# A change to a kernel

A Trainium2 kernel in raw Bass. Each change is traced through the code before it is run; then its result is given, and at the end why.

## The inputs

The reference program's inputs, by name, type and shape:

~~~text
L0_attn_x: float32 [1, 1024, 256]
L0_attn_Wq: float32 [16, 256, 16]
L0_attn_bq: float32 [16, 16]
L0_attn_Wk: float32 [16, 256, 16]
L0_attn_bk: float32 [16, 16]
L0_attn_Wv: float32 [16, 256, 16]
L0_attn_bv: float32 [16, 16]
L0_attn_Wo: float32 [256, 256]
L0_attn_bo: float32 [256]
L0_ffn_router_w: float32 [32, 256]
L0_ffn_router_b: float32 [32]
L0_ffn_gate_w: float32 [32, 192, 256]
L0_ffn_up_w: float32 [32, 192, 256]
L0_ffn_down_w: float32 [32, 256, 192]
L0_ffn_shared_gate_w: float32 [192, 256]
L0_ffn_shared_up_w: float32 [192, 256]
L0_ffn_shared_down_w: float32 [256, 192]
L1_attn_wq: float32 [256, 256]
L1_attn_wk: float32 [256, 256]
L1_attn_wv: float32 [256, 256]
L1_attn_wo: float32 [256, 256]
L1_ffn_w_norm: float32 [256]
L1_ffn_w_router: float32 [256, 32]
L1_ffn_w_gate: float32 [32, 256, 176]
L1_ffn_w_up: float32 [32, 256, 176]
L1_ffn_w_down: float32 [32, 176, 256]
L1_ffn_sw_gate: float32 [256, 704]
L1_ffn_sw_up: float32 [256, 704]
L1_ffn_sw_down: float32 [704, 256]
L1_ffn_w_shared_gate: float32 [256, 1]
~~~

## The kernel

This version passes the check below. Parts that the changes do not touch are left out, as marked.

~~~python
import numpy as np
import concourse.bass as bass
from concourse import mybir
from contextlib import ExitStack
F32 = mybir.dt.float32
BF16 = mybir.dt.bfloat16
I32 = mybir.dt.int32
U32 = mybir.dt.uint32
ALU = mybir.AluOpType
ACT = mybir.ActivationFunctionType
AX = mybir.AxisListType
P = 128
T = 1024
NT = T // P
D = 256
KD = D // P
H = 16
DH = D // H
HG = 4
NG = H // HG
CH = 512
NC = T // CH
TPC = CH // P
E = 32
K = 4
SCALE = DH ** -0.5
LN_EPS = 1e-5
RMS_EPS = 1e-6
BIG = 1.0e30
SKIP = float(1 << 20)
CAP = 128
PARTS = 3
Q_PARTS = ((0, 3, 0), (3, 3, 1), (6, 1, 2))
K_PARTS = ((0, 3), (3, 3), (6, 1))
NPROD = 7
KQ = NPROD * DH
NSH = 2
KX = KQ + NSH
ONES_AT = KQ // 32 * 32
INTER = (192, 176)
SHARED = (192, 704)
HALF = P // 2
FULL = 1
SFULL = tuple(w // P for w in SHARED)
UPC = 2 * FULL + 1
EW = KD * UPC * P + D
TILES = (64, 32)
E0 = (0, TILES[0])
R0 = (0, TILES[0] // 4)
NR = (E, E + 1)
RING = 4
SLOTS_AT = D
GATES_AT = D + K
TOKEN_AT = D + 2 * K
W = TOKEN_AT + 1
def exp_steps():
    return [(c, b) for c in range(NC) for b in range(TPC * (c + 1))]
STEPS = exp_steps()
NSTEP = len(STEPS)
def max_units():
    units = []
    for i in range(NT):
        if i >= TPC:
            units += [(0, i, hh, 1, 0, CH) for hh in range(HG)]
        w = (i % TPC + 1) * P
        n = {1: 4, 2: 2, 3: 1, 4: 1}[w // P]
        units += [(1, i, hh, n, (i // TPC) * CH, w) for hh in range(0, HG, n)]
    return units
MAX_UNITS = max_units()
NMAX = len(MAX_UNITS)
RB = 3
PB = 3
def schedule():
    out = [("max", 0, u) for u in range(NMAX)] + [("rows", 0, c) for c in range(NC)]
    last = NG * NSTEP
    for st in range(last + 2):
        g, s = divmod(st, NSTEP)
        more = [("max", g + 1, u) for u in range(NMAX)][4 * s:4 * s + 4] if g + 1 < NG else []
        if g + 1 < NG and s == NSTEP - 1:
            more += [("rows", g + 1, c) for c in range(NC)]
        if s == TPC + 3 and g < NG:
            more.append(("turn", NC * g))
        if s == 3 and 0 < g < NG:
            more.append(("turn", NC * g - 1))
        for p in range(2):
            if st < last:
                out.append(("score", st, p))
            out += more[:1]
            more = more[1:]
        if st >= 2:
            out.append(("weigh", st - 2))
        out += more
    return out + [("turn", NC * NG - 1)]
SCHEDULE = schedule()
UNITS = [x for x in SCHEDULE if x[0] in ("max", "rows", "turn")]
UNIT_NO = {x: n for n, x in enumerate(UNITS)}
EMPTIED = [sum(y[0] != "rows" for y in UNITS[:n + 1]) for n in range(len(UNITS))]
ROWS_DONE = [sum(y[0] == "rows" for y in UNITS[:n + 1]) for n in range(len(UNITS))]
DIAGONAL = [b >= TPC * c for c, b in STEPS]
def masked_steps(st):
    g, s = divmod(st, NSTEP)
    return g * sum(DIAGONAL) + sum(DIAGONAL[:s + 1])
NORMS = (("attention0a", TPC), ("attention0b", TPC), ("output0", NT), ("experts0", NT), ("sum0", NT),
         ("attention1", NT), ("output1", NT), ("experts1", NT), ("sum1", NT))
SCALED = {name: n + 1 for n, (name, _) in enumerate(NORMS)}
NORMED = {name: sum(t for _, t in NORMS[:n]) for n, (name, _) in enumerate(NORMS)}
POOL_PARTS = ((0, 1), (1, 0), (1, 1))
class Chain:
    def __init__(self, eng, sem):
        self.eng, self.sem, self.n = eng, sem, 0
    def step(self, ins):
        self.n += 1
        ins.then_inc(self.sem, 1)
    def wait(self, back=0):
        self.eng.wait_ge(self.sem, self.n - back)
    def link(self, ins):
        self.step(ins)
        self.wait()
def build(nc, a, out):
    ctx = ExitStack()
    with ctx:
        sems = {}
        def S(name):
            if name not in sems:
                sems[name] = ctx.enter_context(nc.semaphore(name))
            return sems[name]
        def left(L, m, j, part):
            if (m, j) in POOL_PARTS:
                return S(f"left{part}_pool"), len(POOL_PARTS) * L + POOL_PARTS.index((m, j)) + 1
            return S(f"left{part}_dve"), L + 1
        def take_part(eng, L, m, j, part):
            eng.wait_ge(S(f"parts_p{part}_{L}"), 2 * m + j + 1)
            q = qkf[:, j, m, :]
            eng.tensor_tensor(q if part == 1 else parts[:, j, m, 2, :], q, parts[:, j, m, part - 1, :], ALU.subtract)\
               .then_inc(left(L, m, j, part)[0], 1)
        def sb(name, shape, dt=F32):
            return ctx.enter_context(nc.sbuf_tensor(name, shape, dt))
        qk_parts = [nc.dram_tensor(f"qk_parts{L}", (2, PARTS, DH, H, T), BF16).ap() for L in range(2)]
        slot_rows = [nc.dram_tensor(f"slot_rows{L}", (TILES[L] * P, W), F32).ap() for L in range(2)]
        acc = [[nc.dram_tensor(f"acc{L}_{x}", (T + P, D), F32).ap() for x in range(2)] for L in range(2)]
        xres = sb("xres", [P, NT, D])
        xn = sb("xn", [P, NT, W])
        xT = sb("xT", [P, KD, T])
        hb = sb("hb", [P, NT, D])
        identf = sb("identf", [P, P])
        identb = sb("identb", [P, P], BF16)
        mask_q = sb("mask_q", [P, P], BF16)
        before = sb("before", [P, P], BF16)
        ones = sb("ones", [P, P], BF16)
        stats = sb("stats", [P, NT, 6])
        mv = sb("mv", [P, NT, 2])
        rstd = sb("rstd", [P, NT])
        shift = sb("shift", [P, NT])
        ones_row = sb("ones_row", [1, P])
        msq = sb("msq", [P, NT])
        rs_half = sb("rs_half", [P, NT])
        rs_sq = sb("rs_sq", [P, NT])
        w_qkv = sb("w_qkv", [P, 3, KD, D])
        w_o = sb("w_o", [P, KD, D])
        bias_qk = sb("bias_qk", [P, 2, KD])
        bias_v = sb("bias_v", [P, D])
        bias_o = sb("bias_o", [P, D])
        cos_t = sb("cos_t", [P, T])
        sin_t = sb("sin_t", [P, T])
        V = sb("V", [P, NT, H, 32])
        w_sgu = sb("w_sgu", [P, KD, 2 * SHARED[1]])
        w_sdn = sb("w_sdn", [P, SFULL[1] + 1, D])
        w_rt = sb("w_rt", [P, KD, E + 1])
        b_rt = sb("b_rt", [P, E])
        w_nm = sb("w_nm", [P, D])
        QA = sb("QA", [P, H, T], BF16)
        KA = sb("KA", [P, H, T], BF16)
        X = sb("X", [P, 10240])
        qkf = X[:, 0:4096].rearrange("p (a m t) -> p a m t", a=2, m=KD)
        parts = X[:, 4096:10240].bitcast(BF16).rearrange("p (a m r t) -> p a m r t", a=2, m=KD, r=PARTS)
        probs = X[:, 0:PB * 2048].rearrange("p (n h t) -> p n h t", n=PB, h=HG)
        pv_sb = X[:, PB * 2048:PB * 2048 + 1024].rearrange("p (n t) -> p n t", n=2)
        y = X[:, PB * 2048 + 1024:PB * 2048 + 3072].rearrange("p (t n) -> p t n", t=NT)
        swapped = V[:, :, :, :].rearrange("p a b c -> p (a b c)")[:, 0:2 * T].rearrange("p (a t) -> p a t", a=2)
        by_cos = V[:, :, :, :].rearrange("p a b c -> p (a b c)")[:, 2 * T:4 * T].rearrange("p (a t) -> p a t", a=2)
        rden = sb("rden", [P, 2, TPC, HG])
        mx = sb("mx", [P, 2, NT, HG])
        nb = sb("nb", [P, NT, NSH, HG], BF16)
        mT = sb("mT", [NSH * HG, T], BF16)
        acts = QA[:, :, :].rearrange("p h t -> p (h t)").bitcast(F32)
        KAf = KA[:, :, :].rearrange("p h t -> p (h t)").bitcast(F32)
        rows = X[:, 0:RING * W].rearrange("p (r n) -> p r n", r=RING)
        rowsT = X[:, 1088:1600].rearrange("p (r k n) -> p r k n", r=2, k=KD)
        eact = X[:, 1600:2112].rearrange("p (r n) -> p r n", r=2)
        esilu = X[:, 2112:2624].rearrange("p (r n) -> p r n", r=2)
        erows = X[:, 2624:3136].rearrange("p (r n) -> p r n", r=2)
        ssilu = X[:, 3072:4096].rearrange("p (r n) -> p r n", r=2)
        shout = X[:, 4096:6144].rearrange("p (t n) -> p t n", t=NT)
        sum_odd = X[:, 6144:8192].rearrange("p (t n) -> p t n", t=NT)
        onehot = X[:, 8192:9216].rearrange("p (t k e) -> p t k e", t=NT, k=K)
        prod = X[:, 9216:10240].rearrange("p (t k e) -> p t k e", t=NT, k=K)
        w_ex = KAf[:, 0:RING * EW].rearrange("p (r n) -> p r n", r=RING)
        w_rest = KAf[:, RING * EW:RING * (EW + D)].rearrange("p (r n) -> p r n", r=RING)
        empty = sb("empty", [P, W])
        own_first = sb("own_first", [P, RING])
        pause = sb("pause", [P, RING])
        own = sb("own", [P, RING])
        mine = sb("mine", [P, RING, K])
        egate = sb("egate", [P, RING])
        token = sb("token", [P, RING], I32)
        iota_e = sb("iota_e", [P, E])
        iota_t = sb("iota_t", [1, TILES[0]])
        lt_e = sb("lt_e", [P, E, E], BF16)
        lev = sb("lev", [P, NT])
        lg = sb("lg", [P, NT, E + 1])
        top = sb("top", [P, NT, 8])
        tix = sb("tix", [P, NT, 8], U32)
        tixf = sb("tixf", [P, NT, K])
        picked = sb("picked", [P, NT, E], BF16)
        gate = sb("gate", [P, NT, K])
        gall = sb("gall", [P, NT, E])
        gsum = sb("gsum", [P, NT])
        sgate = sb("sgate", [P, NT])
        cnt = sb("cnt", [P, E])
        ntile = sb("ntile", [P, E])
# ... lines 221 to 229 left out
        ps = ctx.enter_context(nc.psum_tensor("ps", [P, 8, CH], F32))
        block = ctx.enter_context(nc.Block())
        @block.sync
        def _(sp):
# ... lines 234 to 237 left out
            def attention_weights(L):
                sp.dma_start(w_qkv[:, :, :, :], a[f"qkv{L}"].rearrange("a (k p) n -> p a k n", p=P))\
                  .then_inc(S(f"w_qkv{L}"), 16)
            def output_weights(L):
                sp.dma_start(w_o[:, :, :], a[f"wo{L}"].rearrange("(k p) n -> p k n", p=P)).then_inc(S(f"w_o{L}"), 16)
            def row_of(dst, name, sem):
                n = dst.shape[1]
                sp.dma_start(dst[:, :], a[name].rearrange("(o n) -> o n", o=1).broadcast_to([P, n])).then_inc(sem, 16)
            def expert_constants(L):
                n, f = (2 * SFULL[L] + 1) * P, SFULL[L]
                sp.dma_start(w_rt[:, :, 0:NR[L]], a[f"router{L}"].rearrange("(k p) n -> p k n", p=P))\
                  .then_inc(S(f"w_router{L}"), 16)
                sp.dma_start(w_sgu[:, :, 0:n], a[f"sgu{L}"]).then_inc(S(f"w_shared{L}"), 16)
                sp.dma_start(w_sdn[:, 0:f, :], a[f"sdn{L}"][0:f * P, :].rearrange("(c p) n -> p c n", p=P))\
                  .then_inc(S(f"w_shared{L}"), 16)
                sp.dma_start(w_sdn[0:SHARED[L] - f * P, f, :], a[f"sdn{L}"][f * P:SHARED[L], :])\
                  .then_inc(S(f"w_shared{L}"), 16)
            def empty_slots(L, i):
                sp.dma_start(slot_rows[L][i * P:(i + 8) * P, :].rearrange("(t p) d -> p t d", p=P),
                             empty[:, :].rearrange("p (o d) -> p o d", o=1).broadcast_to([P, 8, W]))\
                  .then_inc(S(f"slots_empty{L}"), 16)
            def zero_sums(L):
                sp.dma_start(acc[L][0][T:T + P, :], empty[:, 0:D]).then_inc(S(f"acc_start{L}"), 16)
                sp.dma_start(acc[L][1].rearrange("(t p) d -> p t d", p=P),
                             empty[:, 0:D].rearrange("p (o d) -> p o d", o=1).broadcast_to([P, NT + 1, D]))\
                  .then_inc(S(f"acc_start{L}"), 16)
# ... lines 264 to 266 left out
            for L in range(2):
# ... lines 268 to 270 left out
                for m in range(KD):
                    for part in range(PARTS):
                        for j in range(2):
                            if part < 2:
                                sp.wait_ge(S(f"parts_p{part + 1}_{L}"), 2 * m + j + 1)
                            else:
                                sp.wait_ge(*left(L, m, j, 2))
                            sp.dma_start(qk_parts[L][j, part, :, 8 * m:8 * (m + 1), :].rearrange("d h t -> h d t"),
                                         parts[:, j, m, part, :]).then_inc(S(f"parts_out{L}"), 16)
                    sp.wait_ge(S(f"parts_out{L}"), 16 * 2 * PARTS * (m + 1))
                    if m == 0:
                        sp.wait_ge(S(f"k_ones{L}"), 1)
                    for g in range(2 * m, 2 * m + 2):
                        hs = slice(HG * g, HG * (g + 1))
                        for r, n, part in Q_PARTS:
                            src = qk_parts[L][0, part:part + 1, :, hs, :].rearrange("o d h t -> o d (h t)")
                            sp.dma_start(QA[DH * r:DH * (r + n), hs, :].rearrange("p h t -> p (h t)"),
                                         src.broadcast_to([n, DH, HG * T])).then_inc(S(f"qa_rows{L}_{g}"), 16)
# ... lines 289 to 300 left out
                output_weights(L)
                for g in range(NG):
                    sp.wait_ge(S(f"maxT{L}"), NC * (g + 1))
                    for j in range(NSH):
# ... lines 305 to 314 left out
                def weights_in(r, e):
                    sp.dma_start(w_ex[:, r, :], a[f"ex{L}"][bass.ds(e, 1)].rearrange("o p n -> (o p) n"))\
                      .then_inc(S(f"w_ex_{r}"), 16)
                    sp.dma_start(w_rest[0:rest, r, :], a[f"dn{L}"][bass.ds(e, 1)].rearrange("o p n -> (o p) n"))\
                      .then_inc(S(f"w_rest_{r}"), 16)
                def experts_of(i):
                    if L == 1:
                        return [i + r for r in range(RING)]
                    return [sp.value_load(texp_i[0:1, bass.ds(i + r, 1)], min_val=0, max_val=E - 1)
                            for r in range(RING)]
                sp.wait_ge(S(f"attn_proj{L}"), NT)
# ... lines 326 to 350 left out
        def _(pool):
# ... lines 352 to 383 left out
            for L in range(2):
# ... lines 385 to 389 left out
                for m in range(KD):
                    if L == 1:
                        if m == 0:
                            pool.wait_ge(S("rope"), 32)
                        for j in range(2):
# ... lines 395 to 398 left out
                            pool.tensor_tensor(by_cos[:, j, :], qkf[:, j, m, :], cos_t[:, :], ALU.mult)\
                                .then_inc(S("by_cos"), 1)
                    for part in (1, 2):
                        for j in range(2):
                            if (m, j) in POOL_PARTS:
                                take_part(pool, L, m, j, part)
                if L == 1:
                    pool.wait_ge(S("roped"), 2 * KD)
                ch.link(pool.memset(V[:, :, :, DH + 1:], 0.0))
                pool.memset(V[:, :, :, DH:DH + 1], 1.0).then_inc(S(f"v_pad{L}"), 1)
                for st in range(NG * NSTEP):
                    c, b = STEPS[st % NSTEP]
                    if not DIAGONAL[st % NSTEP]:
                        continue
                    off = b * P - c * CH
# ... lines 414 to 426 left out
                def add_rows(blk, r):
                    i = blk * RING + r
                    pool.wait_ge(S("e_sb"), E0[L] + i + 1)
                    pool.tensor_tensor(pause[:, r:r + 1], empty[:, 0:1], empty[:, 1:2], ALU.add).then_inc(S("e_seen"), 1)
                    pool.wait_ge(S(f"acc_start{L}"), 16 * 3)
                    pool.indirect_dma_start(
                        out=acc[L][r % 2], out_offset=bass.IndirectOffsetOnAxis(ap=token[:, r:r + 1], axis=0),
                        in_=erows[:, r % 2, :], in_offset=None,
                        compute_op=ALU.add).then_inc(S(f"added_{r % 2}"), 16)
# ... lines 436 to 441 left out
        def _(pe):
            pe.wait_ge(S("consts"), 1)
            def transposes(tag, src, ready):
                for n in range(NC):
                    pe.wait_ge(*ready[n])
                    for k in range(KD):
                        for i in range(TPC):
                            mm = pe.transpose(ps[:, KD * n + k, i * P:(i + 1) * P],
                                              src[:, TPC * n + i, k * P:(k + 1) * P], identf[:, :])
                        mm.then_inc(S(f"xTp_{tag}"), 1)
            for L in range(2):
                first = NORMED["attention0a" if L == 0 else "attention1"]
                transposes(f"a{L}", xn, [(S("normed"), first + TPC * (n + 1)) for n in range(NC)])
                pe.wait_ge(S(f"w_qkv{L}"), 16)
# ... lines 456 to 470 left out
                for i in range(NT):
                    pe.wait_ge(S(f"qk_sb{L}"), 5 + i // 2)
                    dst = ps[:, 4 + i // 2, i % 2 * D:(i % 2 + 1) * D]
                    for k in range(KD):
                        mm = pe.matmul(dst, xT[:, k, i * P:(i + 1) * P], w_qkv[:, 2, k, :],
                                       start=(k == 0), stop=(k == KD - 1 and L == 1))
                    if L == 0:
                        mm = pe.matmul(dst, ones_row[:, :], bias_v[0:1, :], start=False, stop=True)
                    mm.then_inc(S(f"v_ps{L}"), 1)
                def unit(x):
                    n = UNIT_NO[x]
                    bank = n % RB
                    if n >= RB:
                        if UNITS[n - RB][0] == "rows":
                            pe.wait_ge(S(f"maxT{L}"), ROWS_DONE[n - RB])
                        else:
                            pe.wait_ge(S(f"unit_out{L}"), EMPTIED[n - RB])
                    if x[0] == "max":
                        _, g, u = x
                        _, i, h0, nh, s0, w = MAX_UNITS[u]
                        for j in range(nh):
                            h = HG * g + h0 + j
                            diag = s0 + w == (i + 1) * P
                            mm = pe.matmul(ps[:, bank, j * w:(j + 1) * w], QA[0:KQ, h, i * P:(i + 1) * P],
                                           KA[0:KQ, h, s0:s0 + w], start=True, stop=not diag)
                            if diag:
                                mm = pe.matmul(ps[:, bank, (j + 1) * w - P:(j + 1) * w], identb[:, :], mask_q[:, :],
                                               start=False, stop=True)
                    elif x[0] == "rows":
                        _, g, c = x
                        pe.wait_ge(S(f"neg_max{L}"), g + 1)
                        for i in range(TPC):
                            mm = pe.matmul(ps[0:NSH * HG, bank, i * P:(i + 1) * P],
                                           nb[:, TPC * c + i, :, :].rearrange("p a h -> p (a h)"), identb[:, :],
                                           start=True, stop=True)
                    else:
                        pe.wait_ge(S(f"pv_sb{L}"), x[1] + 1)
                        for i in range(TPC):
# ... lines 509 to 511 left out
                def scores(st, p):
                    g, s = divmod(st, NSTEP)
                    c, b = STEPS[s]
                    off = max(0, b * P - c * CH)
                    if s == 0 and p == 0:
                        pe.wait_ge(S(f"max_rows{L}"), 16 * NSH * (g + 1))
                    if st >= 1:
# ... lines 519 to 524 left out
                def weigh(st):
                    g, s = divmod(st, NSTEP)
                    c, b = STEPS[s]
                    off = max(0, b * P - c * CH)
                    n = NC * g + c
                    pe.wait_ge(S(f"exp{L}"), 2 * st + 2)
                    if DIAGONAL[s]:
                        pe.wait_ge(S(f"masked{L}"), masked_steps(st))
                    if b == 0 and n >= 1:
                        pe.wait_ge(S(f"pv_sb{L}"), n)
                    for x in range(HG):
# ... lines 536 to 538 left out
                for x in SCHEDULE:
                    if x[0] == "max" and x[2] == 0:
                        pe.wait_ge(S(f"qa_rows{L}_{x[1]}"), 16 * (len(Q_PARTS) + len(K_PARTS)))
                    if x == ("score", 0, 0):
                        pe.wait_ge(S(f"v_sb{L}"), NT)
# ... lines 544 to 547 left out
                    elif x[0] == "weigh":
                        weigh(x[1])
                    else:
                        unit(x)
                units_out = (S(f"unit_out{L}"), EMPTIED[-1])
                transposes(f"y{L}", y, [units_out] * NC)
                pe.wait_ge(S(f"w_o{L}"), 16)
                pe.wait_ge(S(f"exp{L}"), 2 * NSTEP * NG)
                if L == 0:
                    pe.wait_ge(S("bias_o"), 48)
                for i in range(NT):
                    pe.wait_ge(S(f"xT_y{L}"), KD * (i // TPC + 1))
                    dst = ps[:, 4 + i // 2, i % 2 * D:(i % 2 + 1) * D]
                    for k in range(KD):
                        mm = pe.matmul(dst, xT[:, k, i * P:(i + 1) * P], w_o[:, k, :],
                                       start=(k == 0), stop=(k == KD - 1 and L == 1))
                    if L == 0:
                        mm = pe.matmul(dst, ones_row[:, :], bias_o[0:1, :], start=False, stop=True)
                    mm.then_inc(S(f"attn_proj{L}"), 1)
                xn_done = (S("normed"), NORMED["experts0"]) if L == 0 else (S("xn_f1"), 0)
                transposes(f"f{L}", xn, [(xn_done[0], xn_done[1] + TPC * (n + 1)) for n in range(NC)])
                pe.wait_ge(S(f"w_router{L}"), 16)
# ... lines 570 to 579 left out
                def shared_up(u):
                    n, j = divmod(u, nsc)
                    if u >= 2:
                        pe.wait_ge(S(f"s_act{L}"), u - 1)
                    for x in range(2 if j < SFULL[L] else 1):
                        col = (x * SFULL[L] + j if j < SFULL[L] else 2 * SFULL[L]) * P
                        for k in range(KD):
                            mm = pe.matmul(ps[:, 2 * (u % 2) + x, :], w_sgu[:, k, col:col + P],
                                           xT[:, k, n * CH:(n + 1) * CH], start=(k == 0), stop=(k == KD - 1))
                    mm.then_inc(S(f"s_gu{L}"), 1)
# ... lines 590 to 592 left out
                for i in range(NT):
                    for j in range(i + 1):
                        mm = pe.matmul(ps[:, 5, i * E:(i + 1) * E], (ones if j < i else before)[:, :],
                                       picked[:, j, :], start=(j == 0), stop=(j == i))
                for j in range(NT):
# ... lines 598 to 603 left out
                for i in range(NT):
# ... lines 605 to 607 left out
                    for j in range(nsc):
                        rows_j = P if j < SFULL[L] else srest
                        mm = pe.matmul(ps[:, 6 + i % 2, 0:D], actv[0:rows_j, j, i * P:(i + 1) * P],
                                       w_sdn[0:rows_j, j, :], start=(j == 0), stop=(j == nsc - 1))
                    mm.then_inc(S(f"sh_down{L}"), 1)
                def e_transpose(blk, r, first):
                    i = blk * RING + r
                    pe.wait_ge(S(f"rows_{r}"), 16 * (R0[L] + blk + 1))
                    if not (first and r < 2):
                        pe.wait_ge(S("rowsT"), E0[L] + i - 1)
                    for k in range(KD):
                        mm = pe.transpose(ps[:, r % 2, k * P:(k + 1) * P], rows[:, r, k * P:(k + 1) * P], identf[:, :])
                    mm.then_inc(S("e_tr"), 1)
                def e_up(blk, r, first):
                    i = blk * RING + r
                    pe.wait_ge(S("rowsT"), E0[L] + i + 1)
                    pe.wait_ge(S(f"w_ex_{r}"), 16 * (R0[L] + blk + 1))
                    if not (first and r < 2):
                        pe.wait_ge(S("e_act"), 2 * (E0[L] + i - 1))
                    for m in range(UPC):
                        for k in range(KD):
                            col = (k * UPC + m) * P
                            mm = pe.matmul(ps[:, 2 + r % 2, m * P:(m + 1) * P], w_ex[:, r, col:col + P],
                                           rowsT[:, r % 2, k, :], start=(k == 0), stop=(k == KD - 1))
                    mm.then_inc(S("e_up"), 1)
                def e_down(blk, r, first):
                    i = blk * RING + r
                    pe.wait_ge(S("e_act"), 2 * (E0[L] + i) + 2)
                    pe.wait_ge(S(f"w_rest_{r}"), 16 * (R0[L] + blk + 1))
                    if not (first and r < 2):
                        pe.wait_ge(S("e_sb"), E0[L] + i - 1)
                    pe.matmul(ps[:, 4 + r % 2, 0:D], eact[:, r % 2, 0:P], w_ex[:, r, KD * UPC * P:EW],
                              start=True, stop=False)
                    mm = pe.matmul(ps[:, 4 + r % 2, 0:D], eact[0:erest, r % 2, P:2 * P], w_rest[0:erest, r, :],
                                   start=False, stop=True)
                    mm.then_inc(S("e_down"), 1)
                def e_block(blk, first, last):
                    for r in range(RING):
                        if not (last and r == RING - 1):
                            e_transpose(blk + (r + 1) // RING, (r + 1) % RING, first and r + 1 < RING)
                        e_up(blk, r, first)
                        if not (first and r == 0):
                            e_down(blk + (-1 if r == 0 else 0), (r - 1) % RING, first)
                pe.wait_ge(S(f"logits_sb{L}"), 1)
                pe.wait_ge(S(f"dest_done{L}"), 1)
# ... lines 653 to 661 left out
        def _(act):
            for L in range(2):
                def xT_copy(tag):
                    for n in range(NC):
                        for k in range(KD):
                            u = KD * n + k
                            act.wait_ge(S(f"xTp_{tag}"), u + 1)
                            nc.scalar.activation(xT[:, k, n * CH:(n + 1) * CH], ps[:, u, :], ACT.Copy)\
                              .then_inc(S(f"xT_{tag}"), 1)
                def norm(i, dst, src):
                    nc.scalar.activation(dst, src, ACT.Identity, bias=shift[:, i:i + 1], scale=rstd[:, i:i + 1])\
                      .then_inc(S("normed"), 1)
                for n in range(NC):
                    act.wait_ge(S("scaled"), SCALED["attention0a"] + n if L == 0 else SCALED["attention1"])
                    for i in range(TPC * n, TPC * (n + 1)):
                        norm(i, xn[:, i, 0:D], xres[:, i, :])
# ... lines 678 to 682 left out
                for m in range(KD):
                    for j in range(2):
                        for n in range(NC):
# ... lines 686 to 688 left out
                            if L == 0:
                                nc.scalar.activation(dst, ps[:, 4 + u % 4, :], ACT.Identity,
                                                     bias=bias_qk[:, j, m:m + 1]).then_inc(S(f"qk_sb{L}"), 1)
                            else:
                                nc.scalar.activation(dst, ps[:, 4 + u % 4, :], ACT.Copy).then_inc(S(f"qk_sb{L}"), 1)
                    for part in range(2):
                        for j in range(2):
                            n = 2 * m + j
                            if part == 0 and L == 0:
                                act.wait_ge(S(f"qk_sb{L}"), (n + 1) * NC)
                            if part == 0 and L == 1:
                                act.wait_ge(S("roped"), n + 1)
                            if part == 1:
                                act.wait_ge(*left(L, m, j, 1))
                            nc.scalar.activation(parts[:, j, m, part, :], qkf[:, j, m, :], ACT.Copy)\
                              .then_inc(S(f"parts_p{part + 1}_{L}"), 1)
                if L == 1:
                    act.wait_ge(S("roped"), 2 * KD)
# ... lines 707 to 712 left out
                def exps(st, p):
                    c, b = STEPS[st % NSTEP]
                    off = max(0, b * P - c * CH)
                    act.wait_ge(S(f"sc{L}"), 2 * st + p + 1)
                    if p == 0 and st >= PB:
                        act.wait_ge(S(f"pv{L}"), st - PB + 1)
                    nc.scalar.activation(probs[:, st % PB, 2 * p:2 * p + 2, off:CH], ps[:, 4 + 2 * p:6 + 2 * p, off:CH],
                                         ACT.Exp, scale=SCALE).then_inc(S(f"exp{L}"), 1)
                def pv_copy(n):
                    g, c = divmod(n, NC)
                    act.wait_ge(S(f"pv{L}"), NSTEP * g + (TPC if c == 0 else NSTEP))
                    if n >= 2:
                        act.wait_ge(S(f"unit{L}"), UNIT_NO[("turn", n - 2)] + 1)
                    nc.scalar.activation(pv_sb[:, n % 2, :], ps[:, RB, :], ACT.Copy).then_inc(S(f"pv_sb{L}"), 1)
                for x in SCHEDULE:
# ... lines 728 to 736 left out
                    elif x[0] == "weigh":
                        g, s = divmod(x[1], NSTEP)
                        if s in (TPC - 1, NSTEP - 1):
                            pv_copy(NC * g + (s == NSTEP - 1))
                xT_copy(f"y{L}")
                act.wait_ge(S("scaled"), SCALED[f"output{L}"])
# ... lines 743 to 745 left out
                for i in range(NT):
                    norm(i, xn[:, i, 0:D] if L == 0 else hb[:, i, :], xres[:, i, :])
                xT_copy(f"f{L}")
                srest, erest = SHARED[L] - SFULL[L] * P, INTER[L] - P
# ... lines 750 to 755 left out
                for u in range(nsc * NC):
# ... lines 757 to 759 left out
                    if u % nsc < SFULL[L]:
                        ins = nc.scalar.activation(ssilu[:, u % 2, :], ps[:, 2 * (u % 2), :], ACT.Silu)
                    else:
                        ins = nc.scalar.activation(ssilu[HALF:HALF + srest, u % 2, :], ps[0:srest, 2 * (u % 2), :],
                                                   ACT.Silu)
# ... lines 765 to 769 left out
                def e_tile(blk, r, first):
                    i = blk * RING + r
                    act.wait_ge(S("e_tr"), E0[L] + i + 1)
                    if not (first and r < 2):
                        act.wait_ge(S("e_up"), E0[L] + i - 1)
                    nc.scalar.activation(rowsT[:, r % 2, :, :].rearrange("p k n -> p (k n)"),
                                         ps[:, r % 2, 0:D], ACT.Copy).then_inc(S("rowsT"), 1)
                def e_silu(blk, r, first):
                    i = blk * RING + r
                    act.wait_ge(S("e_up"), E0[L] + i + 1)
                    if not (first and r < 2):
                        act.wait_ge(S("e_act"), 2 * (E0[L] + i - 1))
                    nc.scalar.activation(esilu[:, r % 2, 0:P], ps[:, 2 + r % 2, 0:P], ACT.Silu).then_inc(S("e_silu"), 1)
                    nc.scalar.activation(esilu[HALF:HALF + erest, r % 2, P:2 * P], ps[0:erest, 2 + r % 2, 2 * P:3 * P],
                                         ACT.Silu).then_inc(S("e_silu"), 1)
                def rows_in(blk, r):
                    act.dma_start(rows[:, r, :], slot_rows[L][bass.ds((blk * RING + r) * P, P), :])\
                       .then_inc(S(f"rows_{r}"), 16)
                def e_block(blk, first, last):
                    for r in range(RING):
                        if not (last and r == RING - 1):
                            e_tile(blk + (r + 1) // RING, (r + 1) % RING, first and r + 1 < RING)
                        e_silu(blk, r, first)
                        if not last:
                            act.wait_ge(S("e_tr"), E0[L] + blk * RING + r + 1)
                            act.wait_ge(S("e_pick"), 2 * (E0[L] + blk * RING + r) + 2)
                            rows_in(blk + 1, r)
                act.wait_ge(S(f"scattered{L}"), 16 * NT * K)
                if L == 0:
                    act.wait_ge(S("tile_expert"), 1)
                for r in range(RING):
                    rows_in(0, r)
                e_tile(0, 0, True)
                e_block(0, True, False)
                with act.Fori(1, TILES[L] // RING - 1) as blk:
                    e_block(blk, False, False)
                e_block(TILES[L] // RING - 1, False, True)
                act.wait_ge(S("scaled"), SCALED[f"sum{L}"])
                for i in range(NT):
                    norm(i, shout[:, i, :], shout[:, i, :])
        @block.vector
        def _(dve):
            ch = Chain(dve, S("dve_own"))
            v = nc.vector
            def inv_sqrt(dst, src, eps, t0, t1):
                y, half, sq = dst[:, t0:t1], rs_half[:, t0:t1], rs_sq[:, t0:t1]
                ch.link(v.tensor_scalar(half, src, eps, None, ALU.add))
                ch.link(v.tensor_scalar(y.bitcast(I32), half.bitcast(I32), -0.5, float(0x5F3759DF), ALU.mult, ALU.add))
                ch.link(v.tensor_scalar(half, half, -0.5, None, ALU.mult))
                for _ in range(3):
                    ch.link(v.tensor_tensor(sq, y, y, ALU.mult))
                    ch.link(v.tensor_tensor(sq, sq, half, ALU.mult))
                    ch.link(v.scalar_tensor_tensor(y, sq, 1.5, y, ALU.add, ALU.mult))
            def scales(t0, t1):
                ch.wait()
                for i in range(t0, t1):
                    ch.step(v.bn_aggr(mv[:, i, :], stats[:, i, :]))
                ch.wait()
                inv_sqrt(rstd, mv[:, t0:t1, 1], LN_EPS, t0, t1)
                v.scalar_tensor_tensor(shift[:, t0:t1], mv[:, t0:t1, 0], -1.0, rstd[:, t0:t1], ALU.mult, ALU.mult)\
                 .then_inc(S("scaled"), 1)
            def add_normed(stage, src, last=False):
                for i in range(NT):
                    dve.wait_ge(S("normed"), NORMED[stage] + i + 1)
                    ins = v.tensor_tensor(xres[:, i, :], xres[:, i, :], src[:, i, :], ALU.add)
                    if last:
                        ins.then_inc(S("final"), 1)
                        continue
                    ch.step(ins)
                    if i >= 1:
                        ch.wait(back=1 if i == 1 else 2)
                        ch.step(v.bn_stats(stats[:, i - 1, :], xres[:, i - 1, :]))
                if not last:
                    ch.wait(back=1)
                    ch.step(v.bn_stats(stats[:, NT - 1, :], xres[:, NT - 1, :]))
                    scales(0, NT)
            halves = (list(range(0, TPC)), list(range(TPC, NT)))
            for L in range(2):
                for n in range(NC if L == 0 else 0):
                    dve.wait_ge(S(f"x_in{n}"), 16)
                    for i in halves[n]:
                        ch.step(v.bn_stats(stats[:, i, :], xres[:, i, :]))
                    scales(TPC * n, TPC * (n + 1))
                for m in range(KD):
                    for j in range(2 if L == 1 else 0):
                        n = 2 * m + j
                        q = qkf[:, j, m, :]
                        dve.wait_ge(S(f"qk_sb{L}"), (n + 1) * NC)
                        if n == 0:
                            dve.wait_ge(S("rope"), 32)
                        swap = [x ^ 1 for x in range(32)]
                        ch.link(v.stream_shuffle(swapped[:, j, :], q, swap))
                        ch.link(v.tensor_tensor(swapped[:, j, :], swapped[:, j, :], sin_t[:, :], ALU.mult))
                        dve.wait_ge(S("by_cos"), n + 1)
                        v.tensor_tensor(q, by_cos[:, j, :], swapped[:, j, :], ALU.add).then_inc(S("roped"), 1)
                    for part in (1, 2):
                        for j in range(2):
                            if (m, j) not in POOL_PARTS:
                                take_part(dve, L, m, j, part)
                for x in UNITS:
                    n = UNIT_NO[x]
                    if x[0] == "rows":
                        continue
                    dve.wait_ge(S(f"unit{L}"), n + 1)
                    if x[0] == "max":
                        _, g, u = x
                        part, i, h0, nh, _, w = MAX_UNITS[u]
                        v.tensor_reduce(mx[:, part, i, h0:h0 + nh],
                                        ps[:, n % RB, 0:nh * w].rearrange("p (h w) -> p h w", h=nh), AX.X, ALU.max)\
                         .then_inc(S(f"unit_out{L}"), 1)
                        if u == NMAX - 1:
                            dve.wait_ge(S(f"unit_out{L}"), EMPTIED[n])
                            ch.link(v.tensor_tensor(mx[:, 1, TPC:NT, :], mx[:, 1, TPC:NT, :], mx[:, 0, TPC:NT, :],
                                                    ALU.max))
                            ch.link(v.tensor_scalar(nb[:, :, 0, :], mx[:, 1, :, :], -1.0, None, ALU.mult))
                            v.scalar_tensor_tensor(nb[:, :, 1, :], mx[:, 1, :, :], -1.0, nb[:, :, 0, :],
                                                   ALU.mult, ALU.subtract).then_inc(S(f"neg_max{L}"), 1)
                    else:
                        g, c = divmod(x[1], NC)
                        t = ps[:, n % RB, :].rearrange("p (i h d) -> p i h d", i=TPC, h=HG)
                        ch.link(v.reciprocal(rden[:, c, :, :], t[:, :, :, DH]))
                        v.tensor_tensor(
                            y[:, TPC * c:TPC * (c + 1), HG * DH * g:HG * DH * (g + 1)].rearrange(
                                "p i (h d) -> p i h d", h=HG),
                            t[:, :, :, 0:DH],
                            rden[:, c, :, :].rearrange("p i (h o) -> p i h o", o=1).broadcast_to([P, TPC, HG, DH]),
                            ALU.mult).then_inc(S(f"unit_out{L}"), 1)
                for i in range(NT):
                    dve.wait_ge(S(f"attn_proj{L}"), i // 2 * 2 + 2)
                    ch.step(v.bn_stats(stats[:, i, :], ps[:, 4 + i // 2, i % 2 * D:(i % 2 + 1) * D]))
                scales(0, NT)
                add_normed(f"output{L}", hb)
                if L == 1:
                    dve.wait_ge(S("scaled"), SCALED["experts1"])
                    ch.link(v.tensor_tensor(msq[:, :], rstd[:, :], rstd[:, :], ALU.mult))
                    ch.link(v.tensor_tensor(msq[:, :], msq[:, :], mv[:, :, 1], ALU.mult))
                    inv_sqrt(msq, msq[:, :], RMS_EPS, 0, NT)
                    for i in range(NT):
                        dve.wait_ge(S("normed"), NORMED["experts1"] + i + 1)
                        v.scalar_tensor_tensor(xn[:, i, 0:D], hb[:, i, :], msq[:, i:i + 1], w_nm[:, :],
                                               ALU.mult, ALU.mult).then_inc(S("xn_f1"), 1)
                if L == 0:
                    dve.wait_ge(S("bias_o"), 48)
                dve.wait_ge(S(f"logits_ps{L}"), 1)
                lps = ps[:, 4, 0:NT * NR[L]].rearrange("p (t e) -> p t e", t=NT)
                if L == 0:
                    ins = v.tensor_tensor(lg[:, :, 0:E], lps,
                                          b_rt[:, :].rearrange("p (o e) -> p o e", o=1).broadcast_to([P, NT, E]), ALU.add)
                else:
                    ins = v.tensor_copy(lg[:, :, :], lps)
                ins.then_inc(S(f"logits_sb{L}"), 1)
                dve.wait_ge(S(f"logits_sb{L}"), 1)
                for i in range(NT):
                    ch.step(v.max(top[:, i, :], lg[:, i, 0:E]))
                ch.wait()
                for i in range(NT):
                    ch.step(v.max_index(tix[:, i, :], top[:, i, :], lg[:, i, 0:E]))
                ch.wait()
                ch.link(v.tensor_copy(tixf[:, :, :], tix[:, :, 0:K]))
                ch.link(v.tensor_tensor(
                    onehot, iota_e[:, :].rearrange("p (a b e) -> p a b e", a=1, b=1).broadcast_to([P, NT, K, E]),
                    tixf[:, :, :].rearrange("p t (k o) -> p t k o", o=1).broadcast_to([P, NT, K, E]), ALU.is_equal))
                with nc.allow_low_precision(reason="zeros and ones"):
                    v.tensor_reduce(picked[:, :, :], onehot.rearrange("p t k e -> p t e k"), AX.X, ALU.add)\
                     .then_inc(S(f"picked{L}"), 1)
                ins = v.tensor_tensor(gate[:, :, :], top[:, :, 0:K], top[:, :, 0:1].broadcast_to([P, NT, K]), ALU.subtract)
                if L == 1:
                    ch.step(ins)
                    ins = v.tensor_tensor(gall[:, :, :], lg[:, :, 0:E], top[:, :, 0:1].broadcast_to([P, NT, E]),
                                          ALU.subtract)
                    ch.wait()
                ins.then_inc(S(f"less_top{L}"), 1)
                dve.wait_ge(S(f"ranks{L}"), 1)
                rank = ps[:, 5, 0:NT * E].rearrange("p (t e) -> p t e", t=NT)
                if L == 0:
                    ch.link(v.tensor_copy(cnt[:, :], ps[:, 5, NT * E:(NT + 1) * E]))
                    levels = big1[:, 0:E * NT].rearrange("p (e t) -> p e t", e=E)
                    ch.link(v.tensor_tensor(levels, cnt[:, :].rearrange("p (e o) -> p e o", o=1).broadcast_to([P, E, NT]),
                                            lev[:, :].rearrange("p (o t) -> p o t", o=1).broadcast_to([P, E, NT]),
                                            ALU.is_gt))
                    ch.link(v.tensor_reduce(ntile[:, :], levels, AX.X, ALU.add))
                    sq = big1.rearrange("p (e f) -> p e f", e=E)
                    ch.link(v.tensor_tensor(sq, lt_e[:, :, :],
                                            ntile[:, :].rearrange("p (o f) -> p o f", o=1).broadcast_to([P, E, E]),
                                            ALU.mult))
                    ch.link(v.tensor_reduce(tbeg[:, :], sq, AX.X, ALU.add))
                    ch.step(v.tensor_tensor(tend[:, :], tbeg[:, :], ntile[:, :], ALU.add))
                    ch.link(v.tensor_scalar(tbeg[:, :], tbeg[:, :], float(P), None, ALU.mult))
                    v.tensor_tensor(dest[:, :, :], rank,
                                    tbeg[:, :].rearrange("p (o e) -> p o e", o=1).broadcast_to([P, NT, E]), ALU.add)\
                     .then_inc(S(f"dest_done{L}"), 1)
                else:
                    ch.step(v.tensor_scalar(dest[:, :, :], rank, CAP - 0.5, SKIP, ALU.is_gt, ALU.mult))
                    ch.link(v.tensor_scalar(tbeg[:, :], iota_e[:, :], float(CAP), None, ALU.mult))
# ... lines 964 to 974 left out
                dve.wait_ge(S(f"gate_exp{L}"), 1 + L)
                ch.link(v.tensor_reduce(gsum[:, :], gate[:, :, :] if L == 0 else gall[:, :, :], AX.X, ALU.add))
                ch.link(v.reciprocal(gsum[:, :], gsum[:, :]))
                if L == 0:
# ... lines 979 to 995 left out
                for u in range(nsc * NC):
                    n, j = divmod(u, nsc)
                    dve.wait_ge(S(f"s_silu{L}"), u + 1)
                    if j < SFULL[L]:
                        ins = v.tensor_tensor(actv[:, j, n * CH:(n + 1) * CH], ps[:, 2 * (u % 2) + 1, :],
                                              ssilu[:, u % 2, :], ALU.mult)
                    else:
                        up = slice(HALF, HALF + srest)
                        ins = v.tensor_tensor(actv[0:srest, j, n * CH:(n + 1) * CH], ps[up, 2 * (u % 2), :],
# ... lines 1005 to 1011 left out
                def e_pick(blk, r, first):
                    i = blk * RING + r
                    dve.wait_ge(S(f"rows_{r}"), 16 * (R0[L] + blk + 1))
                    if not (first and L == 0):
                        dve.wait_ge(S(f"added_{r % 2}"), 16 * (E0[L] // 2 + 2 * blk + r // 2 - 1))
                        dve.wait_ge(S("e_seen"), E0[L] + i - RING + 1)
                    v.scalar_tensor_tensor(mine[:, r, :], rows[:, r, SLOTS_AT:GATES_AT], own[:, r:r + 1],
                                           rows[:, r, GATES_AT:TOKEN_AT], ALU.is_equal, ALU.mult).then_inc(S("e_pick"), 1)
                    v.tensor_copy(token[:, r:r + 1], rows[:, r, TOKEN_AT:W].bitcast(I32)).then_inc(S("e_pick"), 1)
                def e_gate(blk, r):
                    i = blk * RING + r
                    dve.wait_ge(S("e_pick"), 2 * (E0[L] + i) + 2)
                    v.tensor_reduce(egate[:, r:r + 1], mine[:, r, :], AX.X, ALU.add).then_inc(S("e_gate"), 1)
                def e_mult(blk, r, first):
                    i = blk * RING + r
                    dve.wait_ge(S("e_silu"), 2 * (E0[L] + i) + 2)
                    if not (first and r < 2):
                        dve.wait_ge(S("e_down"), E0[L] + i - 1)
                    v.tensor_tensor(eact[:, r % 2, 0:P], ps[:, 2 + r % 2, P:2 * P], esilu[:, r % 2, 0:P], ALU.mult)\
                     .then_inc(S("e_act"), 1)
                    up = slice(HALF, HALF + erest)
                    v.tensor_tensor(eact[0:erest, r % 2, P:2 * P], ps[up, 2 + r % 2, 2 * P:3 * P],
                                    esilu[up, r % 2, P:2 * P], ALU.mult).then_inc(S("e_act"), 1)
                def e_out(blk, r, first):
                    i = blk * RING + r
                    dve.wait_ge(S("e_down"), E0[L] + i + 1)
                    dve.wait_ge(S("e_gate"), E0[L] + i + 1)
                    if not (first and r < 2 and L == 0):
                        dve.wait_ge(S(f"added_{r % 2}"), 16 * (E0[L] // 2 + 2 * blk + r // 2))
                    v.tensor_scalar(erows[:, r % 2, :], ps[:, 4 + r % 2, 0:D], egate[:, r:r + 1], None, ALU.mult)\
                     .then_inc(S("e_sb"), 1)
                def e_block(blk, first, last):
                    for r in range(RING):
                        e_pick(blk, r, first)
                        e_mult(blk, r, first)
                        e_gate(blk, r)
                        if not (first and r == 0):
                            e_out(blk + (-1 if r == 0 else 0), (r - 1) % RING, first)
                    if not last:
                        v.tensor_scalar(own[:, :], own[:, :], float(RING * P), None, ALU.add).then_inc(S("own"), 1)
                        dve.wait_ge(S("own"), L * (TILES[0] // RING - 1) + blk + 1)
# ... lines 1053 to 1068 left out
def kernel(**inputs):
# ... lines 1070 to 1085 left out
    def up(gate, upw):
        n = gate.shape[-1] // P * P
        fill = [(0, 0)] * (gate.ndim - 1) + [(0, HALF - (gate.shape[-1] - n))]
        both = np.concatenate([gate[..., :n], upw[..., :n], np.pad(gate[..., n:], fill), np.pad(upw[..., n:], fill)],
                              axis=-1)
        return np.swapaxes(both.reshape(both.shape[:-2] + (KD, P, both.shape[-1])), -3, -2)
    def expert(gate, upw, down):
        return np.concatenate([up(gate, upw).reshape(E, P, -1), down[:, :P]], axis=-1)
    down0 = g["L0_ffn_down_w"].transpose(0, 2, 1)
    d["ex0"] = expert(g["L0_ffn_gate_w"].transpose(0, 2, 1), g["L0_ffn_up_w"].transpose(0, 2, 1), down0)
# ... lines 1096 to 1106 left out
    d["cos"] = np.tile(np.cos(ang).T, (P // DH, 1)).astype(np.float32)
    d["sin"] = np.tile((np.sin(ang) * sign).T, (P // DH, 1)).astype(np.float32)
    nc = bacc.Bacc("TRN2", target_bir_lowering=False, num_devices=1)
    arrays, args = {}, {}
    for name, x in d.items():
        x = np.ascontiguousarray(x)
        arrays[f"in_{name}"] = x
        args[name] = nc.dram_tensor(f"in_{name}", x.shape, mybir.dt.from_np(x.dtype), kind="ExternalInput").ap()
    out = nc.dram_tensor("out_x", (T, D), F32, kind="ExternalOutput").ap()
    build(nc, args, out)
    r = run_bass_kernel_spmd(nc, [arrays], core_ids=[0])
    return r.results[0]["out_x"].reshape(1, T, D)
~~~

## The check

Each version is built for the chip and then run in the instruction-level simulator with its race detector on. The run must end, and the outputs must be finite and agree with the reference within bounds. A version can fail by a data race, a semaphore race, a deadlock, NaN or inf, wrong values, a read of memory that it has not written, or a refusal by the build. The simulator fills memory that was never written with NaN and refuses most reads of bytes that still belong to an earlier tile.

## Change 1, to the kernel above

~~~diff
--- before.py
+++ after.py
@@ -76,7 +76,7 @@
     for st in range(last + 2):
         g, s = divmod(st, NSTEP)
         more = [("max", g + 1, u) for u in range(NMAX)][4 * s:4 * s + 4] if g + 1 < NG else []
-        if g + 1 < NG and s == NSTEP - 1:
+        if g + 1 < NG and s == NSTEP - 2:
             more += [("rows", g + 1, c) for c in range(NC)]
         if s == TPC + 3 and g < NG:
             more.append(("turn", NC * g))
@@ -104,7 +104,7 @@
          ("attention1", NT), ("output1", NT), ("experts1", NT), ("sum1", NT))
 SCALED = {name: n + 1 for n, (name, _) in enumerate(NORMS)}
 NORMED = {name: sum(t for _, t in NORMS[:n]) for n, (name, _) in enumerate(NORMS)}
-POOL_PARTS = ((0, 1), (1, 0), (1, 1))
+POOL_PARTS = ((1, 0), (1, 1))
 class Chain:
     def __init__(self, eng, sem):
         self.eng, self.sem, self.n = eng, sem, 0
~~~

### Trace

1. Hunk 1, in `schedule()`: the two `("rows", g + 1, c)` entries move from step `s == NSTEP - 1` to `s == NSTEP - 2`. It touches the order of units against scores and weighs, PSUM banks 0 to 2, `nb`, `mT`, and the semaphores `unit`, `unit_out`, `maxT` and `neg_max`. Hunk 2: `POOL_PARTS` loses `(0, 1)`. It touches which engine runs `take_part`, and the counts on `left1_pool`, `left2_pool`, `left1_dve` and `left2_dve`.

2. Sizes for hunk 1. `STEPS` has 4 + 8 = 12 entries, so `NSTEP` is 12. `max_units` gives 1 + 2 + 4 + 4 = 11 units for i below 4, and 16 + 11 for the rest, so `NMAX` is 38. At four per step, s = 0 to 8 take units 0 to 35 and s = 9 takes 36 and 37. At s = 10 the slice is empty, so `more` holds only the two rows. Are the maxima traced before the rows? Yes, one step earlier.

3. Does the unit numbering shift? The turns fall at s = 3 and s = 7, neither between s = 9 and s = 11. `UNITS` therefore keeps the same order, and `UNIT_NO`, `EMPTIED` and `ROWS_DONE` keep every value. Bank reuse is the same: rows c = 0 follows unit 35 in its bank and rows c = 1 follows unit 36, both waited for through `unit_out`.

4. Can the earlier rows deadlock? PE at s = 10 issues score 0, rows 0, score 1, rows 1, then weigh of the step two back. Rows 0 waits `neg_max >= g + 2` for group g + 1. DVE raises it after unit 37, which PE issued at s = 9, and DVE's unit loop needs no exponential of step 10. The turn at s = 7 is already behind in all three streams. No cycle appears.

5. Is `mT` or `QA` overwritten too early? `mT` is one buffer, and SP's copies out of it for group g gate that group's first score through `max_rows`, ten steps earlier. The rows for g + 1 go to other heads `hs`. ACT's own handling of rows is left out, but ordering against the group's first score is unaffected by moving from step 11 to step 10.

6. Hunk 2. Printed callers run `take_part` on Pool if `(m, j) in POOL_PARTS`, otherwise on DVE. Pool now has (1,0) and (1,1), with targets `2 * L + index + 1`: 1 and 2 for L = 0, 3 and 4 for L = 1. Pool performs two increments per layer and part, in that order, so these agree.

7. DVE now takes (0,0) and (0,1), hence two increments per layer on `left1_dve` and two on `left2_dve`. The waiter's target is `return S(f"left{part}_dve"), L + 1`. Does that still name the right increment? For L = 0 it returns 1 for both j = 0 and j = 1, although the subtraction for j = 1 raises the semaphore to 2.

8. Run L = 0, m = 0. ACT copies part 0 for j = 0 and j = 1, raising `parts_p1_0` to 1 and 2. DVE subtracts in place into `qkf[:, 0, 0, :]`, giving `left1_dve` = 1, then starts `qkf[:, 1, 0, :]`. ACT's part 1 waits for 1, copies j = 0, then waits for 1 again and passes at once. It reads `qkf[:, 1, 0, :]` for `parts[:, 1, 0, 1, :]` with nothing ordering it after DVE's in-place write of those 1024 columns. ACT and DVE are separate engines that synchronise only through semaphores, as the Trainium skill's architecture page states. This loop is wholly printed, so no hidden wait intervenes.

9. Part 2 repeats the fault: SP's `sp.wait_ge(*left(L, m, j, 2))` for j = 1 passes at 1, and the DMA reads `parts[:, 1, 0, 2, :]` while DVE may be writing it.

10. For L = 1 the target is 2, already met by layer 0. ACT can then copy even j = 0 before its subtraction, and SP can send out the third part before it is written.

11. Is it rather a semaphore race? Increments of `left1_dve` all come from DVE in order, so value 1 has one meaning; the wait simply names too small a value. A deadlock is excluded because every target is too low, never too high.

12. Weighing: hunk 1 closes. Hunk 2 leaves an unordered DVE write against an ACT read of `qkf[:, 1, 0, :]` on every schedule, met first in layer 0. Wrong values could follow, but the race detector should report the unordered accesses first. The forecast is a data race.

Verdict before the run: it fails with a data race (chance of passing: 3 in 100).

### Result

The version failed with a data race.

~~~text
RaceCondition: Single-core race (core 0)
READ(X) without proper synchronization with prior op WRITE(X) which is DVE instruction #44, but this READ is only synchronized with DVE instructions through #43.
Prior Instruction I-5740 : DVE TensorTensor wait:S[parts_p1_0]>=2 out=[dt.float32@X_set+2048:[[10240, 128], [1, 1024]]] in=[dt.float32@X_set+2048:[[10240, 128], [1, 1024]], dt.bfloat16@X_set+14336:[[20480, 128], [1, 1024]]] op=AluOpType.subtract  update:S[left1_dve]++1
Current Instruction I-4477 : ACT Activation wait:S[left1_dve]>=1 out=[dt.bfloat16@X_set+15360:[[20480, 128], [1, 1024]]] in=[dt.float32@X_set+2048:[[10240, 128], [1, 1024]], 0, 1, 0] func=ActivationFunctionType.Copy  update:S[parts_p2_0]++1
~~~

## Trying a fix

Step 7 found this fault and step 8 the access. DVE #44, I-5740, is the subtraction for (0, 1) at X+2048; I-4477 is ACT's part-1 copy, whose `left1_dve` >= 1 covers only #43. The DVE target must count its parts as the Pool target does.

~~~diff
--- before.py
+++ after.py
@@ -128,5 +128,6 @@
             if (m, j) in POOL_PARTS:
                 return S(f"left{part}_pool"), len(POOL_PARTS) * L + POOL_PARTS.index((m, j)) + 1
-            return S(f"left{part}_dve"), L + 1
+            dve_parts = [(x, z) for x in range(KD) for z in range(2) if (x, z) not in POOL_PARTS]
+            return S(f"left{part}_dve"), len(dve_parts) * L + dve_parts.index((m, j)) + 1
         def take_part(eng, L, m, j, part):
             eng.wait_ge(S(f"parts_p{part}_{L}"), 2 * m + j + 1)
~~~

The targets become 1 and 2 in layer 0, 3 and 4 in layer 1, on both `left1_dve` and `left2_dve`, matching DVE's increments in order, so ACT and SP are both held and neither waits forever. The remaining risk is that a left-out wait before the layer 1 `by_cos` write leaned on Pool's former work on (0, 1), or that left-out ACT code for rows minds the move. Both seem unlikely. Chance of passing: 87 in 100.

The patched version passed the check.

The patched version passed: the recounted `left1_dve` and `left2_dve` targets cure the fault, and both parts of the change stay. It adds no wait and only raises targets to the counts that the data needs, so it gives nothing up. That no left-out wait leaned on Pool's former work on (0, 1), which the forecast guessed, holds under this check; it was not run on a chip. Neither hunk was run alone, so neither is proven apart from the other.

## Why change 1 failed

The rule that decides the case is that a wait covers an increment only if its count cannot be reached without it, so here, where one engine raises the semaphore in order, a target has to count the increment it needs and every one before it. It comes from the code's count and the message; the Trainium skill's architecture page adds that engines run in parallel and are ordered only by semaphores. Before the change DVE raised each of its two semaphores once per layer and (0, 1) waited on the Pool one, so `L + 1` was exact. A chip would be exposed too: ACT could copy the value before subtraction into the second part (not run).

The trace in hindsight. Steps 7 and 8 decided it, and they hold. Step 11 overstates in saying that every target is too low: in layer 0 the target 1 for j = 0 is exact, and so are the Pool targets of step 6. No target is too high, so its exclusion of a deadlock stands. Recounted: 12 steps per group, 38 max units, Pool targets 1, 2 and 3, 4. Steps 9 and 10 name further faults of the same target, on `left2_dve` and in layer 1, where 2 is already met by layer 0; no run shows them, and the patched version's targets remove both. The patched version keeps hunk 1 of the change, so the earlier rows do no harm under this check, as steps 2 to 5 concluded; step 5 rested partly on left-out lines of ACT and SP.

To carry over. When a work item moves from one engine to another, recount the increments each engine's semaphore now receives per layer and compare them with every waiter's formula, especially one like `L + 1` that assumes a single increment.
